# Set-up phase of a sparse graph-attention kernel: regrouping the folded weight, bias and constant products over the PSUM banks, with their semaphore counts

A Trainium2 kernel in raw Bass, reviewed for correctness before it was run.

## The reference

~~~python
import numpy as np
import jax
import jax.numpy as jnp
def _softmax(x, axis=-1):
    return jax.nn.softmax(x, axis=axis)
def _gelu(x):
    return jax.nn.gelu(x, approximate=True)
def _silu(x):
    return jax.nn.silu(x)
def _sigmoid(x):
    return jax.nn.sigmoid(x)
def _layernorm(x, axis=-1, eps=1e-05):
    m = jnp.mean(x, axis=axis, keepdims=True)
    v = jnp.var(x, axis=axis, keepdims=True)
    return (x - m) / jnp.sqrt(v + eps)
def _scatter_add(tgt, idx, src, axis=0):
    return tgt.at[idx].add(src)
def _segment_sum(src, seg, n):
    return jax.ops.segment_sum(src, seg, n)
kernel_name = 'mk_adj_preln_d1_adj_r2_a1c786'
def setup_inputs(seed: int=0):
    np.random.seed(seed)
    _w = jnp.asarray
    def _rec_inputs():
        import jax
        import jax.numpy as jnp
        _gk = jax.random.key(seed)
        x = -0.0005207 + 1.001 * jax.random.normal(jax.random.fold_in(_gk, 1), (8, 1024, 64), jnp.float32)
        _a = jax.random.bernoulli(jax.random.fold_in(_gk, 2), 0.0078125, (8, 1024, 1024))
        adj = _a.astype(jnp.int32)
        return (x, adj)
    x, adj = _rec_inputs()
    def _L0_gnn_setup():
        import jax, jax.numpy as jnp
        import numpy as np
        B, M, D, H, NBT = (128, 128, 64, 8, 5)
        NEG_SLOPE = 0.2
        key = jax.random.key(seed)
        ks = jax.random.split(key, 10)
        s = 1.0 / np.sqrt(D)
        sp = 1.0 / np.sqrt(D * H)
        return {'atom_embeddings': jax.random.normal(ks[0], (B, M, D), dtype=jnp.float32), 'edges': jax.random.randint(ks[1], (B, M, M), 0, NBT, dtype=jnp.int32), 'Wq': jax.random.normal(ks[2], (D, D * H), dtype=jnp.float32) * s, 'bq': jnp.zeros((D * H,), dtype=jnp.float32), 'Wk': jax.random.normal(ks[3], (D, D * H), dtype=jnp.float32) * s, 'bk': jnp.zeros((D * H,), dtype=jnp.float32), 'Wv': jax.random.normal(ks[4], (D, D * H), dtype=jnp.float32) * s, 'bv': jnp.zeros((D * H,), dtype=jnp.float32), 'edge_bias': jax.random.normal(ks[5], (NBT, H), dtype=jnp.float32) * 0.1, 'Wp': jax.random.normal(ks[6], (D * H, D), dtype=jnp.float32) * sp, 'bp': jnp.zeros((D,), dtype=jnp.float32)}
    _L0_gnn_all = _L0_gnn_setup()
    _L0_gnn_in = {k: v for k, v in _L0_gnn_all.items() if k in ('Wq', 'bq', 'Wk', 'bk', 'Wv', 'bv', 'edge_bias', 'Wp', 'bp')}
    del _L0_gnn_all
    return {'x': x, 'adj': adj, 'L0_gnn_Wq': _L0_gnn_in['Wq'], 'L0_gnn_bq': _L0_gnn_in['bq'], 'L0_gnn_Wk': _L0_gnn_in['Wk'], 'L0_gnn_bk': _L0_gnn_in['bk'], 'L0_gnn_Wv': _L0_gnn_in['Wv'], 'L0_gnn_bv': _L0_gnn_in['bv'], 'L0_gnn_edge_bias': _L0_gnn_in['edge_bias'], 'L0_gnn_Wp': _L0_gnn_in['Wp'], 'L0_gnn_bp': _L0_gnn_in['bp']}
def reference(x, adj, L0_gnn_Wq, L0_gnn_bq, L0_gnn_Wk, L0_gnn_bk, L0_gnn_Wv, L0_gnn_bv, L0_gnn_edge_bias, L0_gnn_Wp, L0_gnn_bp):
    import jax
    import jax.numpy as jnp
    def _L0_gnn_ref(atom_embeddings, edges, Wq, bq, Wk, bk, Wv, bv, edge_bias, Wp, bp):
        import jax, jax.numpy as jnp
        import numpy as np
        B, M, D, H, NBT = (128, 128, 64, 8, 5)
        NEG_SLOPE = 0.2
        b, m, d = atom_embeddings.shape
        h = edge_bias.shape[1]
        q = (atom_embeddings @ Wq + bq).reshape(b, m, h, d)
        k = (atom_embeddings @ Wk + bk).reshape(b, m, h, d)
        v = (atom_embeddings @ Wv + bv).reshape(b, m, h, d)
        scale = 1.0 / jnp.sqrt(jnp.asarray(d, dtype=q.dtype))
        scores = jnp.einsum('bmhd,bnhd->bhmn', q, k) * scale
        scores = scores + jnp.transpose(edge_bias[edges], (0, 3, 1, 2))
        scores = jax.nn.leaky_relu(scores, NEG_SLOPE)
        mask = (edges > 0)[:, None, :, :]
        scores = jnp.where(mask, scores, jnp.asarray(-1000000000.0, dtype=scores.dtype))
        attn = jax.nn.softmax(scores, axis=-1)
        out = jnp.einsum('bhmn,bnhd->bmhd', attn, v).reshape(b, m, h * d)
        return out @ Wp + bp
    h = jnp.maximum(_layernorm(x, axis=-1), 0.0)
    x = x + _L0_gnn_ref(h, adj, L0_gnn_Wq, L0_gnn_bq, L0_gnn_Wk, L0_gnn_bk, L0_gnn_Wv, L0_gnn_bv, L0_gnn_edge_bias, L0_gnn_Wp, L0_gnn_bp)
    return x
_drawn_inputs = setup_inputs
def setup_inputs(seed=0):
    import zlib
    import numpy as np
    out = dict(_drawn_inputs(seed))
    spreads = {'L0_gnn_bq': (0.0, 0.8),
     'L0_gnn_bk': (0.0, 0.8),
     'L0_gnn_bv': (0.0, 0.1),
     'L0_gnn_bp': (0.0, 0.1)}
    factors = {'L0_gnn_edge_bias': 6.929}
    for name, (base, spread) in spreads.items():
        noise = np.random.default_rng([zlib.crc32(name.encode()), seed]).standard_normal(out[name].shape)
        drawn = base * np.exp(spread * noise) if base else spread * noise
        out[name] = jnp.asarray(drawn.astype(out[name].dtype))
    for name, factor in factors.items():
        out[name] = (out[name] * factor).astype(out[name].dtype)
    return out
~~~

## The kernel before

This version failed with a data race:

~~~text
PsumBankConflict: PSUM bank conflict (core 0): DVE READ(bank0) and the earlier PE WRITE(bank0) both use PSUM bank 0, partitions 0-31, and nothing orders them: the earlier instruction is PE instruction #50 and engine DVE is only synchronized with PE instructions through #37. Two engines may not access one 2048-byte PSUM bank within the same 32-partition quadrant at the same time, reads included and whether or not their bytes overlap (here partitions 0-63 on PE and 0-63 on DVE): the bank is one single-ported RAM per partition and the hardware does not arbitrate. On trn2 the NEFF runs to completion and NRT reports TRAINIUM_NC_ERROR_TYPE_PSUM_COLLISION (NRT_EXEC_COMPLETED_WITH_ERR, code 1004), a colliding read can return corrupted data and a colliding Activation or DVE write is mostly dropped; measured for every pairing of a PE write, an Activation read or write and a DVE read or write in one block, clean across quadrants and across banks. Order the two with a semaphore wait, or put them on different banks. (neuron-cc's scheduler fences such pairs, in a pass concourse does not run; Tile serializes the accesses to each PSUM bank.)
Prior Instruction I-5821 :  PE Matmult out=[dt.float32@bank0_set+266:[[1024, 64], [1, 1]]] in=[dt.float32@temp_set+2818:[[3712, 64], [1, 1]], dt.float32@temp_set+3458:[[3712, 64], [1, 64]]] start_tensor_calc=True stop_tensor_calc=True tile_size=(64, 64) tile_position=(0, 0) 
[cut]
~~~

Parts that the change does not touch are left out, as marked.

~~~python
from contextlib import ExitStack
import concourse.bass as bass
from concourse import mybir
ALU = mybir.AluOpType
ACT = mybir.ActivationFunctionType
AX_X = mybir.AxisListType.X
F32 = mybir.dt.float32
F32R = mybir.dt.float32r
BF16 = mybir.dt.bfloat16
I32 = mybir.dt.int32
P = 128
NEG = -(2.0 ** 100)
LEAST = -3.0e38
LEAST_KEPT = -(2.0 ** 90)
EPS = 1e-5
def preln_graph_attention(nc, x, adj, Wq, bq, Wk, bk, Wv, bv, edge_bias, Wp, bp, out):
    B, M, D = x.shape
    H = edge_bias.shape[1]
    assert (D, H, M, B % 2) == (64, 8, 1024, 0)
    TILES = B * M // P
    TPG = M // P
    MT = TPG // 2
    BLK = MT * P
    PAIRS = H // 2
    QSCALE = 1.0 / 8.0
    GQ = 16
    GPT = P // GQ
    CAP = 32
    SLOTS = TPG * CAP
    PPG = 4 * TPG
    RING = 8
    LOAD, CONV, COUNT, TURN_A, USED, RANK, VAL, ONEHOT = 0, 4, 6, 5, 7, 8, 9, 9
    MASK, MASK_OUT, MASK_IN, TFILL, QFILL, BETA, COLSUM, VEC = 10, 14, 15, 13, 9, 10, 18, 26
    SCORE, A_LINE, Y, TURN, PV, X_ADD, MOVE_O, PROJ, NORM, SUM, OUT = 17, 19, 20, 21, 22, 24, 26, 31, 32, 34, 35
    K0 = 32
    X_LOAD, CENTER, SQUARES, VARIANCE, RSTD, NORMED, HIGH, LOW, TURN_H, STORE_H = 8, 19, 20, 21, 22, 25, 26, 27, 30, 35
# ... lines 37 to 40 left out
    with ExitStack() as ctx, ExitStack() as prep, ExitStack() as fast:
        def sb(name, shape, dt=F32, stack=ctx):
            return stack.enter_context(nc.sbuf_tensor(name, shape, dt))
        def sem(name):
            return ctx.enter_context(nc.semaphore(name))
# ... lines 46 to 138 left out
        stack_store = nc.dram_tensor("stack_store", (P, B * M), F32, kind="Internal").ap()
        mask_store = nc.dram_tensor("mask_store", (2, GPT * (P + GQ) * SLOTS), BF16, kind="Internal").ap()
# ... lines 141 to 152 left out
        bank = [ctx.enter_context(nc.psum_tensor(f"bank{i}", [P, 1024 if i < 2 else 512], F32)) for i in range(6)]
# ... lines 154 to 290 left out
        def dense_programs():
            UNITS = 2 * H * MT
            A, Y, TURN, SUM, EXP = 3, 4, 5, 5, 6
            PV, DEN_INV, O_COPY, ROWS, NORM, ADD = 15, 18, 22, 24, 25, 26
            CONST = 22
            QT = 5
            TWO_IN = 2
            BETA = 54
            K0 = 32
            ADDS = 1 + H
# ... lines 301 to 360 left out
            def dense_sync(sp):
# ... lines 362 to 382 left out
                def load_stack(b):
                    for rows, store in ((slice(0, D), hi_store), (slice(D, P), lo_store)):
                        sp.dma_start(h_all[rows, :].bitcast(F32), store[:, bass.ds(M * b, M)]).then_inc(stack_in, 16)
                def graphs():
                    with sp.Fori(0, B - 1) as b:
# ... lines 388 to 408 left out
            def dense_gpsimd(pool):
# ... lines 410 to 418 left out
                def step(b, k):
                    if runs(b, k - A):
# ... lines 421 to 426 left out
                        nc.gpsimd.tensor_scalar(d_line[:, i % 2, :], d_w[:, i, :], 5.0, d_a_bias[:, i:i + 1],
                                                ALU.mult, ALU.add).then_inc(a_ready, 1)
                    n = (k + 28) // 8
                    if k >= 4 and k % 8 == 4 and runs(b, k) and runs(b, UNITS * (n // TPG)):
# ... lines 431 to 571 left out
            def dense_scalar(act):
# ... lines 573 to 582 left out
                def q_hi_parts(b, k):
                    c = k // 8 % PAIRS
                    act.wait_ge(q_products, 2 * PAIRS * b + k // 8 + 1)
                    for a in range(2):
                        rows = slice(D * a, D * a + D)
                        nc.scalar.activation(qt[0:D, k // 8 % 2, a, :], misc[rows, :], ACT.Identity,
                                             bias=q_bias[rows, 2 * c + a:2 * c + a + 1]).then_inc(q_hi, 1)
                def copy_v(b, i):
                    c, t = i % TPG // 4 * 2, i % 4 * 2
# ... lines 592 to 637 left out
            def dense_vector(dve):
# ... lines 639 to 651 left out
                def add_beta(g):
# ... lines 653 to 655 left out
                    for half in range(2):
                        dst = d_beta[:, bass.ds(UNITS * g + UNITS // 2 * half, UNITS // 2)]\
                            .rearrange("p (h t) -> p h t", h=H)
                        t = slice(MT * half, MT * half + MT)
                        nc.vector.tensor_tensor(dst, parts[:, 0, :, t], consts, ALU.add).then_inc(beta_parts, 1)
                        dve.wait_ge(beta_parts, 2 * g + half + 1)
                        nc.vector.tensor_tensor(dst, parts[:, 1, :, t], dst, ALU.add).then_inc(beta_ready, 1)
                def q_lo_part(b, k, a):
                    c = k // 8 % PAIRS
# ... lines 665 to 669 left out
                def kind_biases(b, k, t):
# ... lines 671 to 674 left out
                    for i, kind in enumerate((2, 3, 4)):
                        if later(n + 2 * i, 1):
                            dve.wait_ge(kind_steps, n + 2 * i + 1 if i else n)
                        nc.vector.tensor_scalar(share, masks[:, t, :], float(kind), kind_bias[:, kind, head:head + 1],
                                                ALU.is_equal, ALU.mult).then_inc(kind_steps, 1)
                        dve.wait_ge(kind_steps, n + 2 * i + 2)
                        nc.vector.tensor_tensor(unit_bias, unit_bias, share, ALU.add).then_inc(kind_steps, 1)
# ... lines 682 to 696 left out
                def step(b, k):
# ... lines 698 to 701 left out
                    if two:
# ... lines 703 to 705 left out
                        nc.vector.scalar_tensor_tensor(d_shift_neg[:, cols], d_wmax[:, cols], -5.0, beta_two,
                                                       ALU.mult, ALU.subtract).then_inc(neg_ready, 1)
                    if runs(b, k):
                        take_scores(b, k)
                    if two:
                        dve.wait_ge(neg_ready, n + 1)
                        nc.vector.scalar_tensor_tensor(d_shift[:, cols], d_wmax[:, cols], -1.0, d_shift_neg[:, cols],
                                                       ALU.mult, ALU.min).then_inc(shift_ready, 1)
                    if runs(b, k - Y):
                        i = (k - Y) % 8
# ... lines 716 to 766 left out
        def _(sp):
# ... lines 768 to 798 left out
            def move_o(b, t):
# ... lines 800 to 804 left out
                for a, rows in enumerate((slice(0, D), slice(D, P))):
                    sp.dma_start(o_pairs[rows, par], heads[:, :, a]).then_inc(o_moved[par], 16)
                sp.dma_start(den_rows[0:H, par], o_turned[D:D + 1, par]).then_inc(o_moved[par], 16)
            def store_stack(g):
# ... lines 809 to 854 left out
        def _(pool):
# ... lines 856 to 862 left out
            pool.wait_ge(ones_ready, 3)
            nc.gpsimd.tensor_scalar(counts_to[:, :], counts_int[:, :], 1.0, 0.0, ALU.mult, ALU.add).then_inc(consts_ready, 1)
            nc.gpsimd.affine_select(out=lower[:, :], in_=lower[:, :], compare_op=ALU.is_ge, fill=0.0, base=0,
                                    pattern=[[1, P]], channel_multiplier=-1).then_inc(consts_ready, 1)
# ... lines 867 to 872 left out
            def convert(b, t):
# ... lines 874 to 878 left out
                pool.nop(nofuse=True)
                nc.gpsimd.tensor_scalar(adj_bf[:, t % 2, :], adj_in[:, t % 2, :], 1.0, 0.0, ALU.mult, ALU.add)\
                    .then_inc(adj_ready, 1)
            def add_heads(b, t):
                n, row = TPG * b + t, x_res[:, t // MT % 2, t % MT, :]
                pool.wait_ge(proj_taken, 2 * n + 2)
                pool.wait_ge(vec_added, n + 1)
                for i, heads in enumerate((4, 2, 1)):
                    if i:
                        pool.wait_ge(sum_steps, 3 * n + i)
# ... lines 889 to 892 left out
            def line(b, p, u):
# ... lines 894 to 897 left out
                pool.wait_ge(a_bias_ready, PPG // 2 * b + p // 2 + 1)
                pool.nop(nofuse=True)
                nc.gpsimd.tensor_scalar(a_line[:, i % 2, :], w[:, i, :], 5.0, a_bias[:, i:i + 1], ALU.mult, ALU.add)\
                    .then_inc(a_ready, 1)
            def inverse_roots(g):
                var, root, part = row_var[:, tiles_of(g)], row_rstd[:, tiles_of(g)], newton[:, g % 2]
                pool.wait_ge(var_ready, g + 1)
                nc.gpsimd.tensor_scalar(root.bitcast(I32), var.bitcast(I32), -0.5, 1597463007.0, ALU.mult, ALU.add)\
                    .then_inc(newton_steps, 1)
                n = 13 * (g - 1) + 1
                for i in range(3):
                    pool.wait_ge(newton_steps, n)
                    nc.gpsimd.tensor_tensor(part, root, root, ALU.mult).then_inc(newton_steps, 1)
                    pool.wait_ge(newton_steps, n + 1)
                    nc.gpsimd.tensor_tensor(part, part, var, ALU.mult).then_inc(newton_steps, 1)
                    pool.wait_ge(newton_steps, n + 2)
                    nc.gpsimd.tensor_scalar(part, part, -0.5, 1.5, ALU.mult, ALU.add).then_inc(newton_steps, 1)
                    pool.wait_ge(newton_steps, n + 3)
                    nc.gpsimd.tensor_tensor(root, root, part, ALU.mult).then_inc(newton_steps, 1)
                    n += 4
                pool.wait_ge(newton_steps, n)
                pool.nop(nofuse=True).then_inc(rstd_ready, 1)
            def step(b, s):
                p = pair(b, s, A_LINE)
# ... lines 922 to 934 left out
                if t is not None and t % MT == 0:
                    half, g = t // MT % 2, b + t // TPG
                    pool.wait_ge(x_res_in[half], 16 * g + 16)
                    nc.gpsimd.tensor_tensor(x_res[:, half], x_res[:, half],
                                            out_const[:, :].unsqueeze(1).to_broadcast([P, MT, D]), ALU.add)\
                        .then_inc(x_added, 1)
            for s in range(K0):
                step(0, s)
            for b in range(B):
                for s in range(K0, K0 + PPG):
                    step(b, s)
            pool.wait_ge(kinds_known, 1)
            with pool.If(pool.value_load(other_kinds[0:1, 0:1]) > 0):
                dense_gpsimd(pool)
        @block.tensor
        def _(pe):
            pe.wait_ge(weights_in, 16 * 6)
            pe.wait_ge(ident_ready, 1)
            for src, dst, c0 in ((wq_in, turn_banks[0], 0), (wk_in, turn_banks[0], 256), (wv_in, turn_banks[1], 0)):
                for c in range(PAIRS):
                    pe.transpose(dst[:, c0 + D * c:c0 + D * c + D], src[:, P * c:P * c + P], ident[0:D, 0:D])
            pe.transpose(turn_banks[1][:, 256:268], vec_rows, ident[0:12, 0:12]).then_inc(w_turned, 1)
            pe.wait_ge(wT_ready, 4)
            both = slice(0, D), slice(D, P)
            def fold_scores():
                for a, rows in enumerate(both):
                    for c in range(PAIRS):
                        last = pe.matmul(fold_banks[a][0:D, (D + 1) * c:(D + 1) * c + D + 1], wqT[rows, c, :], wkT[rows, c, :],
                                         start=True, stop=True)
                last.then_inc(fold_ready, 1)
            def fold_biases():
                for a, rows in enumerate(both):
                    for c in range(PAIRS):
                        for dst in both:
                            last = pe.matmul(fold_banks[a][dst, 264 + c:265 + c], wkT[rows, c, 0:D], bq_col[rows, c:c + 1],
                                             start=True, stop=True)
                last.then_inc(fold_ready, 1)
            def fold_values():
                pe.wait_ge(wp_landed, 16 * 3)
                pe.wait_ge(ones_ready, 1)
                pe.wait_ge(bias_products, PAIRS)
                for a, rows in enumerate(both):
                    for c in range(PAIRS):
                        pe.matmul(value_banks[a][0:D, D * c:D * c + D], wvT[rows, c, :], wp_in[rows, c, :], start=True, stop=True)
                    sums = fold_banks[a][:, 272:276]
                    pe.matmul(sums, ones[rows, :], bqk[rows, :], start=True, stop=False)
                    pe.matmul(sums, ones[0:1, :], eb_row[:, a, :], start=False, stop=True)
                for c in range(PAIRS):
                    pe.matmul(value_banks[0][:, 256:256 + D], ones, wp_bv[:, c, :], start=(c == 0), stop=False)
                pe.matmul(value_banks[0][:, 256:256 + D], ones[0:1, :], bp_row, start=False, stop=True).then_inc(fold_ready, 1)
            def turn_rows(g, j, dst):
                for i in range(MT):
                    last = pe.transpose(dst[:, P * i:P * i + P], natural_of(g)[:, MT * j + i, :].bitcast(F32), ident[:, :])
                last.then_inc(nl_turned, 1)
            def adj_bank_uses(b, s):
                t = tile(b, s, TURN_A)
                if t is not None:
                    yield adj_copied, TPG * b + t + 1
                t = tile(b, s, COUNT)
                if t is not None:
                    yield cnt_ready, TPG * b + t + 1
                due = piece(b, s, PROJ, 2)
                if due is not None:
                    yield proj_taken, 2 * (TPG * b + due[0]) + due[1] + 1
            def q_bank_uses(b, s):
                t = tile(b, s, RANK)
                if t is not None:
                    yield val_ready, TPG * b + t + 1
                due = beta_piece(b, s, BETA)
                if due is not None:
                    yield beta_picked, 2 * (b + due[0]) + due[1] + 1
                due = q_piece(b, s, QFILL)
# ... lines 1007 to 1025 left out
            def scores(b, p):
# ... lines 1027 to 1033 left out
                for u in range(2):
                    g = 2 * i + u
                    keys = t_sb[:, t % 2, g].rearrange("p t j -> p (t j)")
                    dst = row_bank[:, SLOTS * u:SLOTS * u + SLOTS]
                    pe.matmul(dst, q_hi[:, y % 2, GPT * (t % 2) + g, :], keys, start=True, stop=False)
                    last = pe.matmul(dst, q_lo[:, y % 2, GPT * (t % 2) + g, :], keys, start=False, stop=True)
                last.then_inc(scores_ready, 1)
            def turn_y(b, p):
# ... lines 1042 to 1050 left out
            def gather_keys(b, t, f):
# ... lines 1052 to 1058 left out
                for i in range(2):
                    last = pe.matmul(t_bank[:, 256 * i:256 * i + 256], natural_of(g)[:, 2 * f + i, :],
                                     onehot[:, t % 2, 2 * f + i].rearrange("p g j -> p (g j)"), start=True, stop=True)
                last.then_inc(t_filled, 1)
            def gather_masks(b, t, f):
# ... lines 1064 to 1124 left out
            def step(b, s):
# ... lines 1126 to 1169 left out
                if due is not None:
# ... lines 1171 to 1176 left out
                    for a in range(2):
                        for k, part in enumerate((g_hi, g_lo)):
                            last = pe.matmul(misc[:, 256 * a:256 * a + 256],
                                             part[:, 2 * c + a].rearrange("p z d -> p (z d)"), keys,
# ... lines 1181 to 1190 left out
                g = every(b, s, VEC, PPG)
                if g is not None:
                    free(q_bank_uses, b, s, i)
                    pe.wait_ge(mean_ready, b + g + 1)
                    pe.wait_ge(w_sum_ready, 1)
                    for a in range(2):
                        last = pe.matmul(misc[:, 0:D], mean_rep[:, :], w_sum[:, a, :], start=(a == 0), stop=(a == 1))
                    last.then_inc(vec_done, 1)
                    i += 1
                for j in range(2):
                    g = coming(b, s, TURN_H + 4 * j)
                    if g is not None:
                        pe.wait_ge(nl_lo, g + 1)
                        free(q_bank_uses, b, s, i)
                        turn_rows(g, j, misc)
                        i += 1
                if isinstance(b, int) and b == B - 1 and s == K0 + 16:
                    free(q_bank_uses, b, s, i)
                    pe.wait_ge(flag_steps, 7)
                    pe.transpose(misc[0:1, 0:P], flag_col[:, :], ident[:, :]).then_inc(flag_turned, 1)
            fold_scores()
            pe.wait_ge(plain_ready, 1)
            for s in range(COUNT + 1):
                step(0, s)
            pe.wait_ge(nl_lo, 1)
            for j in range(2):
                turn_rows(0, j, (t_bank, m_bank)[j])
            fold_biases()
            pe.wait_ge(consts_ready, 7)
            for s in range(COUNT + 1, QFILL):
                step(0, s)
            fold_values()
            pe.wait_ge(folded, 6)
            pe.wait_ge(stack_copied, 2)
            for s in range(QFILL, K0):
                if s == SCORE:
                    pe.wait_ge(folded, 8)
                    pe.wait_ge(hi_weights, 10)
                step(0, s)
            for b in range(B):
                for s in range(K0, K0 + PPG):
                    step(b, s)
            pe.wait_ge(kinds_known, 1)
            with pe.If(pe.value_load(other_kinds[0:1, 0:1]) > 0):
                dense_tensor(pe)
        @block.scalar
        def _(act):
            for dst, src in ((wq_in, Wq), (wk_in, Wk), (wv_in, Wv)):
                act.dma_start(dst, src).then_inc(weights_in, 16)
            for i, src in enumerate((bq, bk, bv)):
                act.dma_start(vec_rows[PAIRS * i:PAIRS * i + PAIRS, :], src.rearrange("(c p) -> c p", p=P)).then_inc(weights_in, 16)
            act.dma_start(wp_in, Wp.rearrange("(c p) d -> p c d", p=P)).then_inc(wp_landed, 16)
            def squares(g):
                act.wait_ge(centered, g + 1)
                if g >= 1:
# ... lines 1246 to 1258 left out
                    act.wait_ge(stack_stored[g % 2], 16 * (g // 2))
                nc.scalar.activation(stack_of(g)[:, BLK * j:BLK * j + BLK], src, ACT.Copy).then_inc(stack_copied, 1)
            squares(0)
            act.wait_ge(var_ready, 1)
            nc.scalar.activation(row_std[:, tiles_of(0)], row_var[:, tiles_of(0)], ACT.Sqrt).then_inc(std_ready, 1)
            act.wait_ge(w_turned, 1)
            for dst, src in ((wqT, turn_banks[0][:, 0:256]), (wkT[:, :, 0:D], turn_banks[0][:, 256:512]),
                             (wvT, turn_banks[1][:, 0:256])):
                nc.scalar.activation(dst, src.rearrange("p (c d) -> p c d", d=D), ACT.Copy)
            nc.scalar.activation(wkT[:, :, D], turn_banks[1][:, 260:264], ACT.Copy)
            nc.scalar.activation(temp[:, 2816:2828], turn_banks[1][:, 256:268], ACT.Copy).then_inc(wT_ready, 4)
            high(0)
            act.wait_ge(consts_ready, 7)
            nc.scalar.activation(flag_parts[:, 2:3], zeros[:, 0:1], ACT.Exp)
            both = slice(0, D), slice(D, P)
            def high_weights():
                act.wait_ge(fold_ready, 1)
                for a in range(2):
                    parts = fold_banks[a][0:D, 0:260].rearrange("p (c d) -> p c d", d=D + 1)
                    for rows in both:
                        nc.scalar.activation(g_hi[rows].rearrange("p (c a) z d -> p a c z d", a=2)[:, a],
                                             parts[:, :, 0:D].unsqueeze(2).to_broadcast([D, PAIRS, 2, D]),
                                             ACT.Copy, scale=QSCALE).then_inc(hi_weights, 1)
                        nc.scalar.activation(u_rep[rows, 0].rearrange("p (c a) q -> p a c q", a=2)[:, a],
                                             parts[:, :, D:D + 1].to_broadcast([D, PAIRS, GQ]),
                                             ACT.Copy, scale=QSCALE).then_inc(hi_weights, 1)
            def value_weights():
                act.wait_ge(fold_ready, 3)
                for a in range(2):
                    nc.scalar.activation(w_pair[both[a], :, D * a:D * a + D],
                                         value_banks[a][0:D, 0:256].rearrange("p (c d) -> p c d", d=D), ACT.Copy)\
                        .then_inc(hi_weights, 1)
            def copy_adj(b, t):
                n = TPG * b + t
                act.wait_ge(a_turned, n + 1)
                if later(n, 2):
                    act.wait_ge(mask_filled, 4 * n - 4)
                nc.scalar.activation(adj_t[:, t % 2].rearrange("p t m -> p (t m)"), adj_bank[:, :].bitcast(BF16), ACT.Square,
                                     accum_out=square_sums_adj[:, bass.ds(n, 1)]).then_inc(adj_copied, 1)
            def copy_masks(b, t, f):
                n = TPG * b + t
                act.wait_ge(mask_filled, 4 * n + f + 1)
                if f == 0 and later(n, 2):
                    act.wait_ge(mask_stored[t % 2], 16 * (MT * b + t // 2))
                nc.scalar.activation(mask_own[:, t % 2].rearrange("p g t j -> p t g j")[:, 2 * f:2 * f + 2],
                                     m_bank[:, :].rearrange("p (t g j) -> p t g j", t=2, g=GPT),
                                     ACT.Identity, bias=mask_bias[:, :], scale=-NEG).then_inc(mask_copied, 1)
            def copy_keys(b, t, f):
                n = TPG * b + t
                act.wait_ge(t_filled, 4 * n + f + 1)
                if f == 0 and later(n, 2):
                    act.wait_ge(nat_done, 4 * n - 4)
                nc.scalar.activation(t_sb[:, t % 2].rearrange("p g t j -> p t g j")[:, 2 * f:2 * f + 2],
                                     t_bank[:, :].rearrange("p (t g j) -> p t g j", t=2, g=GPT), ACT.Copy)\
                    .then_inc(t_copied, 1)
# ... lines 1314 to 1335 left out
            def high_q(b, y, c):
                for a in range(2):
# ... lines 1338 to 1342 left out
                    nc.scalar.activation(q_hi[:, y % 2, :, GQ * head:GQ * head + GQ],
                                         misc[:, 256 * a:256 * a + 256].rearrange("p (g q) -> p g q", q=GQ),
                                         ACT.Identity, bias=q_bias[:, head:head + 1]).then_inc(q_hi_ready, 1)
            def step(b, s):
                p = pair(b, s, TURN)
# ... lines 1348 to 1401 left out
        def _(dve):
            def center(g):
# ... lines 1404 to 1406 left out
                nc.vector.scalar_tensor_tensor(rows_of(g), row_sum[:, tiles_of(g)].unsqueeze(2).to_broadcast([P, TPG, D]),
                                               -1.0 / D, rows_of(g), ALU.mult, ALU.add).then_inc(centered, 1)
            def variance(g):
                dve.wait_ge(squares_ready, g + 1)
                nc.vector.tensor_reduce(square_sum[:, tiles_of(g)], x_sq[:, :, :], AX_X, ALU.add).then_inc(square_sums, 1)
                dve.wait_ge(square_sums, g + 1)
                nc.vector.tensor_scalar(row_var[:, tiles_of(g)], square_sum[:, tiles_of(g)], 1.0 / D, EPS, ALU.mult, ALU.add)\
                    .then_inc(var_ready, 1)
            def normed(g):
                dve.wait_ge(rstd_ready, g + 1)
                nc.vector.scalar_tensor_tensor(rows_of(g), rows_of(g), 0.0,
                                               row_rstd[:, tiles_of(g)].unsqueeze(2).to_broadcast([P, TPG, D]),
                                               ALU.max, ALU.mult).then_inc(h_ready, 1)
            def low(g):
                part = natural_of(g)
                dve.wait_ge(nl_hi, g + 1)
                nc.vector.tensor_tensor(part[:, :, D:P], rows_of(g), part[:, :, 0:D].bitcast(F32), ALU.subtract)\
                    .then_inc(nl_lo, 1)
            both = slice(0, D), slice(D, P)
            center(0)
            dve.wait_ge(ident_ready, 1)
            nc.vector.tensor_reduce(same_q[:, :], ident[:, :].rearrange("p (h q) -> p q h", q=GQ), AX_X, ALU.add)
            nc.vector.tensor_reduce(same_h[:, :], ident[:, :].rearrange("p (h q) -> p h q", q=GQ), AX_X, ALU.add)\
                .then_inc(flag_steps, 1)
            nc.vector.tensor_copy(ident_bf[:, :], ident[:, :])
            nc.vector.tensor_tensor(both_halves[:, :], ident[:, 0:D], ident[:, D:P], ALU.add)
            nc.vector.tensor_scalar(ones_r[:, :], ident[:, 0:2], 0.0, 1.0, ALU.mult, ALU.add)
            dve.wait_ge(flag_steps, 1)
            nc.vector.tensor_copy(groups[:, :], same_h[:, :]).then_inc(plain_ready, 1)
            variance(0)
            dve.wait_ge(std_ready, 1)
            nc.vector.reciprocal(row_rstd[:, tiles_of(0)], row_std[:, tiles_of(0)]).then_inc(rstd_ready, 1)
            normed(0)
            low(0)
            dve.wait_ge(wT_ready, 4)
            dve.wait_ge(wp_landed, 16 * 3)
            nc.vector.scalar_tensor_tensor(bqk, bq_col, QSCALE, bk_col, ALU.mult, ALU.mult)
            for c in range(PAIRS):
                nc.vector.tensor_scalar(wp_bv[:, c, :], wp_in[:, c, :], bv_col[:, c:c + 1], None, ALU.mult)\
                    .then_inc(bias_products, 1)
            dve.wait_ge(consts_ready, 7)
            def low_weights():
                dve.wait_ge(hi_weights, 8)
                for a in range(2):
                    parts = fold_banks[a][0:D, 0:260].rearrange("p (c d) -> p c d", d=D + 1)
                    for rows in both:
                        for z in range(2):
                            g_hi_part, g_lo_part = (part[rows].rearrange("p (c a) z d -> p a z c d", a=2)[:, a, z]
                                                    for part in (g_hi, g_lo))
                            nc.vector.scalar_tensor_tensor(g_lo_part, parts[:, :, 0:D], QSCALE, g_hi_part.bitcast(F32),
                                                           ALU.mult, ALU.subtract)
                        u_hi, u_lo = (u_rep[rows, k].rearrange("p (c a) q -> p a c q", a=2)[:, a] for k in range(2))
                        nc.vector.scalar_tensor_tensor(u_lo, parts[:, :, D:D + 1].to_broadcast([D, PAIRS, GQ]),
                                                       QSCALE, u_hi.bitcast(F32), ALU.mult, ALU.subtract).then_inc(folded, 1)
                dve.wait_ge(fold_ready, 2)
                for a in range(2):
                    nc.vector.tensor_scalar(q_bias[:, :].rearrange("p (c a) -> p a c", a=2)[:, a],
                                            fold_banks[a][:, 264:268], QSCALE, None, ALU.mult).then_inc(folded, 1)
            def constants():
                dve.wait_ge(fold_ready, 3)
                for a in range(2):
                    nc.vector.tensor_copy(head_const[:, :].rearrange("p (c a) -> p a c", a=2)[:, a],
                                          fold_banks[a][:, 272:276]).then_inc(flag_steps, 1)
                nc.vector.tensor_copy(out_const[:, :], value_banks[0][:, 256:256 + D]).then_inc(folded, 2)
                dve.wait_ge(flag_steps, 3)
                nc.vector.tensor_tensor(same_h[:, :], same_h[:, :], head_const[:, :], ALU.mult).then_inc(heads_ready, 1)
                dve.wait_ge(heads_ready, 1)
                nc.vector.tensor_reduce(head_rows[:, :], same_h[:, :], AX_X, ALU.add).then_inc(consts_done, 1)
                dve.wait_ge(consts_done, 1)
            def take_counts(b, t):
                n = TPG * b + t
                dve.wait_ge(cnt_done, n + 1)
                dve.nop(nofuse=True)
                nc.vector.tensor_tensor_reduce(cnt[:, t % 2, :], adj_bank[:, 0:TPG * GPT], zeros[:, :], 1.0, 0.0,
                                               ALU.add, ALU.add, cnt_sums[:, t % TPG:t % TPG + 1]).then_inc(cnt_ready, 1)
            def flag_used(b, t):
                n = TPG * b + t
                dve.wait_ge(cnt_ready, n + 1)
                if later(n, 2):
                    dve.wait_ge(rank_done, n - 1)
                nc.vector.tensor_scalar(used[:, t % 2, :], cnt[:, t % 2, :], 1.0, None, ALU.min).then_inc(used_ready, 1)
            def take_ranks(b, t):
                n = TPG * b + t
                dve.wait_ge(rank_done, n + 1)
                if later(n, 2):
                    dve.wait_ge(onehot_ready, 4 * n - 4)
                dve.nop(nofuse=True)
                nc.vector.tensor_tensor_reduce(val[:, t % 2, :], q_bank[:, 0:TPG * GPT], used[:, t % 2, :], 1.0, 0.0,
                                               ALU.mult, ALU.max, val_max[:, t % TPG:t % TPG + 1]).then_inc(val_ready, 1)
            def low_q(b, y, c):
                for a in range(2):
                    head, n = 2 * c + a, 4 * b + y
                    dve.wait_ge(q_hi_ready, 8 * n + 2 * c + 2)
                    nc.vector.scalar_tensor_tensor(q_lo[:, y % 2, :, GQ * head:GQ * head + GQ],
                                                   misc[:, 256 * a:256 * a + 256].rearrange("p (g q) -> p g q", q=GQ),
                                                   q_bias[:, head:head + 1],
                                                   q_hi[:, y % 2, :, GQ * head:GQ * head + GQ].bitcast(F32),
                                                   ALU.add, ALU.subtract).then_inc(q_lo_ready, 1)
            def pick_beta(b, g, half):
                n = b + g
                dve.wait_ge(beta_done, 2 * n + half + 1)
                nc.vector.scalar_tensor_tensor(beta_pick[:, half], misc[:, :].rearrange("p (g q) -> p g q", q=GQ),
                                               head_rows[:, :], same_q[:, :].unsqueeze(1).to_broadcast([P, CAP, GQ]),
                                               ALU.add, ALU.mult).then_inc(beta_picked, 1)
                dve.wait_ge(beta_picked, 2 * n + half + 1)
                nc.vector.tensor_reduce(beta[:, bass.ds(2 * PPG * b + 2 * PPG * g + CAP * half, CAP)],
                                        beta_pick[:, half], AX_X, ALU.add).then_inc(beta_ready, 1)
            def take_scores(b, p, u):
                n, t, i = PPG * b + p, p // 4, slot(p, u)
                if u == 0:
# ... lines 1517 to 1520 left out
                    dve.wait_ge(scores_ready, n + 1)
                dve.nop(nofuse=True)
                nc.vector.tensor_tensor_reduce(w[:, i, :], row_bank[:, SLOTS * u:SLOTS * u + SLOTS],
                                               mask_rows[:, t % 2, p % 4 * 2 + u, :], 0.25, LEAST_KEPT,
# ... lines 1525 to 1536 left out
            def step(b, s):
# ... lines 1538 to 1568 left out
                if four:
# ... lines 1570 to 1575 left out
                    nc.vector.scalar_tensor_tensor(shift_neg[:, cols], wmax[:, cols], -5.0, beta_four,
                                                   ALU.mult, ALU.subtract).then_inc(neg_ready, 1)
                due = piece(b, s, ONEHOT, 4)
                if due is not None:
                    mark(b, *due)
                if four:
                    dve.wait_ge(neg_ready, n + 1)
                    nc.vector.scalar_tensor_tensor(shift[:, cols], wmax[:, cols], -1.0, shift_neg[:, cols],
                                                   ALU.mult, ALU.min).then_inc(shift_ready, 1)
                if t is not None and t % TPG == TPG - 1:
                    dve.wait_ge(val_ready, TPG * b + t + 1)
# ... lines 1587 to 1607 left out
            def norm(b, t, e):
# ... lines 1609 to 1611 left out
                if e == 0:
                    sums = adj_bank[:, 2 * P:2 * P + H]
                    nc.vector.tensor_scalar(den[:, :], sums, 1e-30, None, ALU.max).then_inc(den_ready, 1)
                    nc.vector.tensor_scalar(alone[:, :], sums[:, 0:1], 0.5, None, ALU.is_lt).then_inc(alone_ready, 1)
                    dve.wait_ge(den_ready, n + 1)
                    nc.vector.reciprocal(den_inv[:, :], den[:, :]).then_inc(den_inv_ready, 1)
# ... lines 1618 to 1630 left out
            def flags(s):
                if s == K0 + 12:
                    dve.wait_ge(vals_noted, B)
                    nc.vector.tensor_scalar(val_top[:, :], val_top[:, :], -float(CAP), None, ALU.add).then_inc(flag_steps, 1)
                if s == K0 + 13:
                    dve.wait_ge(kinds_noted, B)
                    dve.wait_ge(flag_steps, 4)
                    nc.vector.tensor_reduce(flag_parts[:, 0:1], square_sums_adj[:, :], AX_X, ALU.max).then_inc(flag_steps, 1)
                    nc.vector.tensor_reduce(flag_parts[:, 1:2], val_top[:, :], AX_X, ALU.max).then_inc(flag_steps, 1)
                if s == K0 + 14:
                    dve.wait_ge(flag_steps, 6)
                    nc.vector.tensor_reduce(flag_col[:, :], flag_parts[:, 0:2], AX_X, ALU.max).then_inc(flag_steps, 1)
                if s == K0 + 17:
                    dve.wait_ge(flag_turned, 1)
                    nc.vector.tensor_reduce(flag_top[:, :], misc[0:1, 0:P], AX_X, ALU.max).then_inc(flag_steps, 1)
                    dve.wait_ge(flag_steps, 8)
                    nc.vector.tensor_scalar(other_kinds[:, :], flag_top[:, :], 0.0, None, ALU.is_gt).then_inc(kinds_known, 1)
            for s in range(K0):
# ... lines 1649 to 1665 left out
_INS = ["x", "adj", "L0_gnn_Wq", "L0_gnn_bq", "L0_gnn_Wk", "L0_gnn_bk", "L0_gnn_Wv", "L0_gnn_bv",
        "L0_gnn_edge_bias", "L0_gnn_Wp", "L0_gnn_bp"]
def kernel(**inputs):
# ... lines 1669 to 1674 left out
    for name in _INS:
        a = _np.ascontiguousarray(inputs[name])
        arrays[f"in_{name}_dram"] = a
        args.append(nc.dram_tensor(f"in_{name}_dram", a.shape, _mybir.dt.from_np(a.dtype), kind="ExternalInput").ap())
    shape = tuple(inputs["x"].shape)
    out = nc.dram_tensor("out_0_dram", shape, _mybir.dt.float32, kind="ExternalOutput").ap()
# ... lines 1681 to 1684 left out
~~~

## The change

The set-up phase folds the query, key, value and output weights into combined matrices, bias columns and constants. The change issues the query-bias products together with the score products, so that every TensorE write to `fold_banks` ends before `fold_ready` reaches 1. The bias-times-bias sums move to free columns of `value_banks`, and the Vector engine copies the one bias column into both partition halves of `q_bias`. `fold_ready` now counts to two, and its waits are lowered to match.

~~~diff
--- before.py
+++ after.py
@@ -958,26 +958,21 @@
             both = slice(0, D), slice(D, P)
             def fold_scores():
                 for a, rows in enumerate(both):
                     for c in range(PAIRS):
-                        last = pe.matmul(fold_banks[a][0:D, (D + 1) * c:(D + 1) * c + D + 1], wqT[rows, c, :], wkT[rows, c, :],
+                        pe.matmul(fold_banks[a][0:D, (D + 1) * c:(D + 1) * c + D + 1], wqT[rows, c, :], wkT[rows, c, :],
+                                  start=True, stop=True)
+                        last = pe.matmul(fold_banks[a][0:D, 264 + c:265 + c], wkT[rows, c, 0:D], bq_col[rows, c:c + 1],
                                          start=True, stop=True)
-                last.then_inc(fold_ready, 1)
-            def fold_biases():
-                for a, rows in enumerate(both):
-                    for c in range(PAIRS):
-                        for dst in both:
-                            last = pe.matmul(fold_banks[a][dst, 264 + c:265 + c], wkT[rows, c, 0:D], bq_col[rows, c:c + 1],
-                                             start=True, stop=True)
                 last.then_inc(fold_ready, 1)
             def fold_values():
                 pe.wait_ge(wp_landed, 16 * 3)
                 pe.wait_ge(ones_ready, 1)
                 pe.wait_ge(bias_products, PAIRS)
                 for a, rows in enumerate(both):
                     for c in range(PAIRS):
                         pe.matmul(value_banks[a][0:D, D * c:D * c + D], wvT[rows, c, :], wp_in[rows, c, :], start=True, stop=True)
-                    sums = fold_banks[a][:, 272:276]
+                    sums = value_banks[a][:, 328:332]
                     pe.matmul(sums, ones[rows, :], bqk[rows, :], start=True, stop=False)
                     pe.matmul(sums, ones[0:1, :], eb_row[:, a, :], start=False, stop=True)
                 for c in range(PAIRS):
                     pe.matmul(value_banks[0][:, 256:256 + D], ones, wp_bv[:, c, :], start=(c == 0), stop=False)
@@ -1214,9 +1209,8 @@
                 step(0, s)
             pe.wait_ge(nl_lo, 1)
             for j in range(2):
                 turn_rows(0, j, (t_bank, m_bank)[j])
-            fold_biases()
             pe.wait_ge(consts_ready, 7)
             for s in range(COUNT + 1, QFILL):
                 step(0, s)
             fold_values()
@@ -1282,9 +1276,9 @@
                         nc.scalar.activation(u_rep[rows, 0].rearrange("p (c a) q -> p a c q", a=2)[:, a],
                                              parts[:, :, D:D + 1].to_broadcast([D, PAIRS, GQ]),
                                              ACT.Copy, scale=QSCALE).then_inc(hi_weights, 1)
             def value_weights():
-                act.wait_ge(fold_ready, 3)
+                act.wait_ge(fold_ready, 2)
                 for a in range(2):
                     nc.scalar.activation(w_pair[both[a], :, D * a:D * a + D],
                                          value_banks[a][0:D, 0:256].rearrange("p (c d) -> p c d", d=D), ACT.Copy)\
                         .then_inc(hi_weights, 1)
@@ -1457,17 +1451,18 @@
                                                            ALU.mult, ALU.subtract)
                         u_hi, u_lo = (u_rep[rows, k].rearrange("p (c a) q -> p a c q", a=2)[:, a] for k in range(2))
                         nc.vector.scalar_tensor_tensor(u_lo, parts[:, :, D:D + 1].to_broadcast([D, PAIRS, GQ]),
                                                        QSCALE, u_hi.bitcast(F32), ALU.mult, ALU.subtract).then_inc(folded, 1)
+                for a in range(2):
+                    for rows in both:
+                        last = nc.vector.tensor_scalar(q_bias[rows, :].rearrange("p (c a) -> p a c", a=2)[:, a],
+                                                       fold_banks[a][0:D, 264:268], QSCALE, None, ALU.mult)
+                    last.then_inc(folded, 1)
+            def constants():
                 dve.wait_ge(fold_ready, 2)
                 for a in range(2):
-                    nc.vector.tensor_scalar(q_bias[:, :].rearrange("p (c a) -> p a c", a=2)[:, a],
-                                            fold_banks[a][:, 264:268], QSCALE, None, ALU.mult).then_inc(folded, 1)
-            def constants():
-                dve.wait_ge(fold_ready, 3)
-                for a in range(2):
                     nc.vector.tensor_copy(head_const[:, :].rearrange("p (c a) -> p a c", a=2)[:, a],
-                                          fold_banks[a][:, 272:276]).then_inc(flag_steps, 1)
+                                          value_banks[a][:, 328:332]).then_inc(flag_steps, 1)
                 nc.vector.tensor_copy(out_const[:, :], value_banks[0][:, 256:256 + D]).then_inc(folded, 2)
                 dve.wait_ge(flag_steps, 3)
                 nc.vector.tensor_tensor(same_h[:, :], same_h[:, :], head_const[:, :], ALU.mult).then_inc(heads_ready, 1)
                 dve.wait_ge(heads_ready, 1)
~~~

## The check

The check is the build for the chip, then a run in the instruction-level simulator with its race detector on. The run must end, and the outputs must be finite and agree with the reference within bounds. The ways it can end:

A. it passes
B. a data race: two accesses to the same memory (SBUF, PSUM or DRAM) that nothing orders, a PSUM bank conflict among them
C. a semaphore race: a wait that different increments can meet, or an increment or clear that is not ordered with a wait and can change what the wait sees
D. deadlock or hang: instructions wait on each other for ever, whether the build finds the cycle, the simulator stops, or the run times out
E. NaN or inf turns up in an output or on the way
F. wrong values: finite, but they differ from the reference by more than the check allows
G. a read of memory that was never written or still holds another tile's data, or an access out of bounds
H. the build refuses the kernel: no space, an operand or instruction that the hardware rules do not allow, or a check of the builder such as low-precision accumulation
I. the chip stops the program with an error

## The review, before the run

**The old conflict on `fold_banks`.** PE writes columns 0:260 and 264:268 in `fold_scores`. The last bias matmul (a=1, c=3) carries `last.then_inc(fold_ready, 1)`. ACT reads after `act.wait_ge(fold_ready, 1)`. DVE reads after `dve.wait_ge(hi_weights, 8)`, and high_weights makes 2·2·2 = 8 increments. So PE, ACT and DVE use these banks one after the other. `fold_values` no longer writes them, so the reported conflict is closed.

**Inputs of the moved matmuls.** `bq_col` lies in `temp[:, 2816:2828]`. Its copy carries `then_inc(wT_ready, 4)`, and PE waits for that before `fold_scores()`. This is safe.

**Counts.** `fold_ready` is 1 after scores and 2 after values; the visible waits are 1, 2 and 2. `folded` gets 4 from the u_lo loop, 2 from q_bias and 2 from out_const. That meets PE's waits for 6 and 8. `hi_weights` gets 8 + 2 = 10. No cycle appears: `folded` ≥ 6 needs only `fold_ready` ≥ 1.

**q_bias.** Two 64-partition writes per `a` read PSUM partitions 0:64 and cover both halves. The increment sits on the second write of an in-order engine. `g_lo` already writes partitions 64:128 from PSUM 0:64. Values equal the old double matmul.

**Accumulation flags.** In `value_banks[a]` the value products are complete before `sums` starts. The `sums` group closes with `stop=True` before `value_banks[0][:, 256:320]` opens with `start=(c == 0)`. Clearing written-bits leaves data in place, so nothing is lost. Columns 328:332 overlap neither 0:256 nor 256:320 and fit a 512-column bank.

**Reuse of `value_banks`.** PE waits `folded` ≥ 8 and `hi_weights` ≥ 10 at `SCORE`. The moved head_const reads precede the `folded` increment by 2 on the same engine, so they are covered.

**`value_banks` between ACT and DVE: least trusted.** Both readers are released by the same event. ACT runs `act.wait_ge(fold_ready, 2)` and then reads `value_banks[0][0:D, 0:256]` and `value_banks[1][0:D, 0:256]`. DVE runs `dve.wait_ge(fold_ready, 2)` and then reads `value_banks[0][:, 328:332]`, `value_banks[1][:, 328:332]` and `value_banks[0][:, 256:320]`.

Partitions 0-63 are shared, so the bank and the quadrants coincide on both banks. Disjoint columns do not help. The Trainium skill's "PSUM — Partial Sum Buffer" says ScalarE and VectorE reads of one bank and quadrant collide even on different bytes. The checker's message likewise says "reads included".

Nothing visible orders the two. `low_weights` waits `hi_weights` ≥ 8, but the two increments of `value_weights` take it to 10, and DVE waits for no 10. ACT does not wait for `folded` ≥ 8 or `flag_steps` in `value_weights` either. The old code already had this pairing for out_const on `value_banks[0]`, but it stopped earlier. The change adds two DVE reads and extends the pairing to `value_banks[1]`.

An implicit order could come from the call sites, which are left out. If ACT calls `value_weights` before a `high_q` whose `q_hi_ready` DVE awaits in `low_q` ahead of `constants`, the pair is ordered. A chain through `onehot_ready`, `mask_filled` and `copy_masks` could order it the other way. If both are called at the same step near `QFILL`, there is no order. A `dve.wait_ge(hi_weights, 10)` at the top of `constants` would settle it.

**Numerics.** The folded products and scales are unchanged; only their storage moved.

Chances: A 0.38, B 0.49, C 0.02, D 0.03, E 0.01, F 0.03, G 0.02, H 0.02, I 0.00.

Forecast: B

## The result

The version failed with a data race.

~~~text
PsumBankConflict: PSUM bank conflict (core 0): Activation READ(bank3) and the earlier DVE READ(bank3) both use PSUM bank 5, partitions 0-31, and nothing orders them: the earlier instruction is DVE instruction #43 and engine Activation is only synchronized with DVE instructions through #21. Two engines may not access one 2048-byte PSUM bank within the same 32-partition quadrant at the same time, reads included and whether or not their bytes overlap (here partitions 0-127 on DVE and 0-63 on Activation): the bank is one single-ported RAM per partition and the hardware does not arbitrate. On trn2 the NEFF runs to completion and NRT reports TRAINIUM_NC_ERROR_TYPE_PSUM_COLLISION (NRT_EXEC_COMPLETED_WITH_ERR, code 1004), a colliding read can return corrupted data and a colliding Activation or DVE write is mostly dropped; measured for every pairing of a PE write, an Activation read or write and a DVE read or write in one block, clean across quadrants and across banks. Order the two with a semaphore wait, or put them on different banks. (neuron-cc's scheduler fences such pairs, in a pass concourse does not run; Tile serializes the accesses to each PSUM bank.)
Prior Instruction I-25895 : DVE TensorCopy out=[dt.float32@out_const_set:[[64, 128], [1, 64]]] in=[dt.float32@bank3_set+256:[[512, 128], [1, 64]]]  update:S[folded]+=2
Current Instruction I-20274 : ACT Activation wait:S[fold_ready]>=2 out=[dt.float32@w_pair_set:[[512, 64], [128, 4], [1, 64]]] in=[dt.float32@bank3_set:[[512, 64], [1, 256]], 0, 1, 0] func=ActivationFunctionType.Copy  update:S[hi_weights]++1
~~~

## The repair

A later version passed the same check. Against the failing version:

~~~diff
--- before.py
+++ after.py
@@ -1453,18 +1453,19 @@
                         nc.vector.scalar_tensor_tensor(u_lo, parts[:, :, D:D + 1].to_broadcast([D, PAIRS, GQ]),
                                                        QSCALE, u_hi.bitcast(F32), ALU.mult, ALU.subtract).then_inc(folded, 1)
                 for a in range(2):
                     for rows in both:
                         last = nc.vector.tensor_scalar(q_bias[rows, :].rearrange("p (c a) -> p a c", a=2)[:, a],
                                                        fold_banks[a][0:D, 264:268], QSCALE, None, ALU.mult)
                     last.then_inc(folded, 1)
             def constants():
                 dve.wait_ge(fold_ready, 2)
+                dve.wait_ge(hi_weights, 10)
                 for a in range(2):
                     nc.vector.tensor_copy(head_const[:, :].rearrange("p (c a) -> p a c", a=2)[:, a],
                                           value_banks[a][:, 328:332]).then_inc(flag_steps, 1)
                 nc.vector.tensor_copy(out_const[:, :], value_banks[0][:, 256:256 + D]).then_inc(folded, 2)
                 dve.wait_ge(flag_steps, 3)
                 nc.vector.tensor_tensor(same_h[:, :], same_h[:, :], head_const[:, :], ALU.mult).then_inc(heads_ready, 1)
                 dve.wait_ge(heads_ready, 1)
                 nc.vector.tensor_reduce(head_rows[:, :], same_h[:, :], AX_X, ALU.add).then_inc(consts_done, 1)
                 dve.wait_ge(consts_done, 1)
~~~

## Why

**The two readers.** After the change, the bank behind `value_banks[0]` is read by two engines. ACT reads it in `value_weights`, through `value_banks[a][0:D, 0:256]`. DVE reads it in `constants`, through `value_banks[a][:, 328:332]` and then `value_banks[0][:, 256:256 + D]`.

The tool's prior instruction is the copy into `out_const`, which updates `folded` by 2. Its current instruction is the activation into `w_pair` from column 0 on partitions 0-63, which is the a = 0 trip of `value_weights`. Both read the tensor `bank3`. The message calls it PSUM bank 5: `bank0` and `bank1` have 1024 fp32 columns and take two banks each, `bank2` takes bank 4, and `bank3` takes bank 5.

**Why nothing orders them.** PE's second `fold_ready` increment releases both engines: `act.wait_ge(fold_ready, 2)` on one and `dve.wait_ge(fold_ready, 2)` on the other. That orders each reader after the PE writes, and says nothing about the two readers against each other.

The only `hi_weights` wait shown on DVE is the 8 in `low_weights`. `high_weights` supplies those eight, at two increments for each of two row halves and two values of `a`. `value_weights` raises the count to 9 and 10, and no printed DVE line waited for those. `value_weights` waits only for `fold_ready`.

The run confirms that no order came from elsewhere: ACT "is only synchronized with DVE instructions through #21", and the copy is #43. The columns 256:320 and 0:256 are disjoint, but the rule goes by bank and quadrant, and partitions 0-63 are common to both.

**What the change did.** It issued the query-bias products with the score products (the PE write in the earlier message, at column 266, is one of them) and moved the bias sums out of `fold_banks`. The run no longer reports the earlier conflict there. The reported pair is older. Before the change, `value_weights` and the `out_const` copy both waited for `fold_ready` at 3 and read `value_banks[0]`. The earlier run stopped on another pair first.

The change also added a DVE read to each of the two `value_banks`. Those reads had the same missing order against ACT. The message names only the `out_const` copy.

**The repair.** The single added line is `dve.wait_ge(hi_weights, 10)`, ahead of every read in `constants`. The tenth increment belongs to the a = 1 activation of `value_weights`, and ACT works in order. So when DVE passes, both ACT reads of `value_banks` are complete.

One wait therefore covers both banks, the two `head_const` copies and the `out_const` copy. It is a cure, because the two engines are now truly ordered. The later version passed the same check.

The printed lines show no cycle through the new wait: `value_weights` itself waits for `fold_ready` at 2, which PE raises before it waits for `folded`. The call sites are left out, but the later version ran to its end. The remaining `dve.wait_ge(fold_ready, 2)` is implied by the new wait, since ACT passed the same count first. Nothing else changed in the repair.

**Not settled.** The message states a missing order. It does not show that the two reads overlapped in simulated time. Whether the version before the change would have stopped at this pair once its first conflict was gone was not run.

## On a chip

Yes, it could do harm whenever the two reads overlap in time: the Trainium skill's page "PSUM — Partial Sum Buffer" reports measurements on trn2 in which ScalarE and VectorE reads of one bank and quadrant, disjoint columns included, raised a collision error and mostly returned wrong data. Here that could corrupt `w_pair`, `out_const` or `head_const`, and the run would as a rule end with status 1004; near the edge of the overlap the page reports wrong data even without the error. Nothing shown says whether the two would in fact overlap on a chip.

## The review in hindsight

The forecast was right, and the cause was the one it trusted least. The deciding step was "Both readers are released by the same event", followed by the count that `low_weights` waits for 8 while `value_weights` takes `hi_weights` to 10, so that no printed DVE wait covers the ACT reads. It also held that disjoint columns do not help and that reads count.

The wait it proposed at the top of `constants` is the line the repair added, apart from its place just after the existing wait. It noted that the `out_const` pairing was older than the change, and that is the pair the tool named.

The possible implicit orders through `q_hi_ready` or `copy_masks` depended on call sites that are left out. The run showed that no such order covered this pair.

## What to carry to other kernels

When two engines wait for the same producer semaphore and then read one PSUM bank, the shared wait orders each after the producer and leaves them unordered with each other. List every reader and writer per bank and 32-partition quadrant, and ask for a wait between each pair on different engines, reads and disjoint columns included. When results move to free columns of another bank to escape a conflict, repeat that list for the new bank. A checker that stops at its first conflict leaves later pairs unexamined, so older pairs need the same tracing as changed ones.
